# A change to a kernel

A Trainium2 kernel in raw Bass for eight cores. Each change is traced through the code before it is run; then its result is given, and at the end why.

## The reference

~~~python
import numpy as np
import jax
import jax.numpy as jnp
def _softmax(x, axis=-1):
    return jax.nn.softmax(x, axis=axis)
def _gelu(x):
    return jax.nn.gelu(x, approximate=True)
def _silu(x):
    return jax.nn.silu(x)
def _sigmoid(x):
    return jax.nn.sigmoid(x)
def _layernorm(x, axis=-1, eps=1e-5):
    m = jnp.mean(x, axis=axis, keepdims=True)
    v = jnp.var(x, axis=axis, keepdims=True)
    return (x - m) / jnp.sqrt(v + eps)
def _scatter_add(tgt, idx, src, axis=0):
    return tgt.at[idx].add(src)
def _segment_sum(src, seg, n):
    return jax.ops.segment_sum(src, seg, n)
kernel_name = 'mk_seq_preln_d1_jaxref_1024_16c090'
def setup_inputs(seed: int = 0):
    np.random.seed(seed)
    _w = jnp.asarray
    def _L0_attn_setup():
        import jax, jax.numpy as jnp
        import numpy as np
        HEADS = 16
        def fenwick_mask(T):
            m = np.zeros((T, T), dtype=bool)
            for i in range(T):
                j = i + 1
                while j <= T:
                    m[i, j - 1] = True
                    j += j & -j
                step = 1
                while i - step >= 0:
                    m[i, i - step] = True
                    step *= 2
            m &= np.tril(np.ones((T, T), dtype=bool))
            return jnp.asarray(m)
        key = jax.random.key(seed)
        ks = jax.random.split(key, 4)
        B, T, C = (2, 2048, 1024)
        x = jax.random.normal(ks[0], (B, T, C), dtype=jnp.float32)
        W_qkv = jax.random.normal(ks[1], (C, 3 * C), dtype=jnp.float32) * C ** (-0.5)
        b_qkv = jnp.zeros((3 * C,), dtype=jnp.float32)
        W_proj = jax.random.normal(ks[2], (C, C), dtype=jnp.float32) * C ** (-0.5)
        b_proj = jnp.zeros((C,), dtype=jnp.float32)
        return {'x': x, 'W_qkv': W_qkv, 'b_qkv': b_qkv, 'W_proj': W_proj, 'b_proj': b_proj}
    _L0_attn_in = _L0_attn_setup()
    def _L0_ffn_setup():
        import jax, jax.numpy as jnp
        import numpy as np
        D_MODEL = 1024
        M = 64
        INNER = 16
        key = jax.random.key(seed)
        ks = jax.random.split(key, 9)
        def init(k, shape, fan_in):
            bound = 1.0 / np.sqrt(fan_in)
            return jax.random.uniform(k, shape, jnp.float32, -bound, bound)
        x = jax.random.normal(ks[0], (16, 4096, D_MODEL), dtype=jnp.float32)
        Win = init(ks[1], (D_MODEL, M), D_MODEL)
        bin_ = init(ks[2], (M,), D_MODEL)
        W1 = init(ks[3], (M, INNER), 1)
        b1 = init(ks[4], (M, INNER), 1)
        W2 = init(ks[5], (M, INNER), INNER)
        b2 = init(ks[6], (M,), INNER)
        Wout = init(ks[7], (M, D_MODEL), M)
        bout = init(ks[8], (D_MODEL,), M)
        return {'x': x, 'Win': Win, 'bin_': bin_, 'W1': W1, 'b1': b1, 'W2': W2, 'b2': b2, 'Wout': Wout, 'bout': bout}
    _L0_ffn_in = _L0_ffn_setup()
    _d = {
        "L0_attn_x": _L0_attn_in["x"],
        "L0_attn_W_qkv": _L0_attn_in["W_qkv"],
        "L0_attn_b_qkv": _L0_attn_in["b_qkv"],
        "L0_attn_W_proj": _L0_attn_in["W_proj"],
        "L0_attn_b_proj": _L0_attn_in["b_proj"],
        "L0_ffn_Win": _L0_ffn_in["Win"],
        "L0_ffn_bin_": _L0_ffn_in["bin_"],
        "L0_ffn_W1": _L0_ffn_in["W1"],
        "L0_ffn_b1": _L0_ffn_in["b1"],
        "L0_ffn_W2": _L0_ffn_in["W2"],
        "L0_ffn_b2": _L0_ffn_in["b2"],
        "L0_ffn_Wout": _L0_ffn_in["Wout"],
        "L0_ffn_bout": _L0_ffn_in["bout"],
    }
    _x0 = _d["L0_attn_x"]
    _d["L0_attn_x"] = jax.random.normal(jax.random.fold_in(jax.random.key(seed), 1), (16, 2048, 1024), dtype=_x0.dtype)
    del _x0
    return _d
def reference(L0_attn_x, L0_attn_W_qkv, L0_attn_b_qkv, L0_attn_W_proj, L0_attn_b_proj, L0_ffn_Win, L0_ffn_bin_, L0_ffn_W1, L0_ffn_b1, L0_ffn_W2, L0_ffn_b2, L0_ffn_Wout, L0_ffn_bout):
    def _L0_attn_ref(x, W_qkv, b_qkv, W_proj, b_proj):
        import jax, jax.numpy as jnp
        import numpy as np
        HEADS = 16
        def fenwick_mask(T):
            m = np.zeros((T, T), dtype=bool)
            for i in range(T):
                j = i + 1
                while j <= T:
                    m[i, j - 1] = True
                    j += j & -j
                step = 1
                while i - step >= 0:
                    m[i, i - step] = True
                    step *= 2
            m &= np.tril(np.ones((T, T), dtype=bool))
            return jnp.asarray(m)
        B, T, C = x.shape
        H = HEADS
        Dh = C // H
        scale = Dh ** (-0.5)
        qkv = (x @ W_qkv + b_qkv).reshape(B, T, 3, H, Dh)
        qkv = jnp.transpose(qkv, (2, 0, 3, 1, 4))
        q, k, v = (qkv[0], qkv[1], qkv[2])
        attn = jnp.einsum('bhtd,bhsd->bhts', q, k) * scale
        mask = fenwick_mask(T)
        attn = jnp.where(mask[None, None], attn, -jnp.inf)
        attn = jax.nn.softmax(attn, axis=-1)
        out = jnp.einsum('bhts,bhsd->bhtd', attn, v)
        out = jnp.transpose(out, (0, 2, 1, 3)).reshape(B, T, C)
        return out @ W_proj + b_proj
    def _L0_ffn_ref(x, Win, bin_, W1, b1, W2, b2, Wout, bout):
        import jax, jax.numpy as jnp
        import numpy as np
        D_MODEL = 1024
        M = 64
        INNER = 16
        s = jnp.einsum('btd,dm->btm', x, Win) + bin_
        h = jax.nn.relu(s[..., None] * W1 + b1)
        g = jnp.einsum('btmh,mh->btm', h, W2) + b2
        out = jnp.einsum('btm,md->btd', g, Wout) + bout
        return out
    x = L0_attn_x
    x = x + _L0_attn_ref(_layernorm(x, axis=-1), L0_attn_W_qkv, L0_attn_b_qkv, L0_attn_W_proj, L0_attn_b_proj)
    x = x + _L0_ffn_ref(_layernorm(x, axis=-1), L0_ffn_Win, L0_ffn_bin_, L0_ffn_W1, L0_ffn_b1, L0_ffn_W2, L0_ffn_b2, L0_ffn_Wout, L0_ffn_bout)
    return x
~~~

## The kernel

This version passes the check below. Parts that the changes do not touch are left out, as marked.

~~~python
import contextlib
import numpy as np
import concourse.bass as bass
import concourse.mybir as mybir
from concourse.bass_utils import run_bass_kernel_spmd
F32 = mybir.dt.float32
BF16 = mybir.dt.bfloat16
AF = mybir.ActivationFunctionType
OP = mybir.AluOpType
T, CH, BPC, NCORE = 2048, 256, 2, 8
C, H = 1024, 16
TPC = CH // 128
NCH = T // CH
NDC = C // 128
NIDX = BPC * NCH
NTL = NIDX * TPC
# ... lines 17 to 33 left out
        while i - step >= 0:
            m[i, i - step] = True
            step *= 2
    m &= np.tril(np.ones((t, t), dtype=bool))
    return m
def qg_of(t):
    return t % (NCH * TPC)
def far_of(t):
    return [o for o in FAR if qg_of(t) * 128 >= o]
FARS = [sum(len(far_of(u)) for u in range(t)) for t in range(NTL + 1)]
# ... lines 44 to 51 stand in the diff
                 ("WO", z, 3), ("K", a, 0), ("PJ", b, 2), ("PJ", b, 3), ("K", a, 1), ("K", a, 2), ("K", a, 3),
                 ("V", a, 0), ("WI", b, 0), ("V", a, 1), ("V", a, 2), ("PJ", n, 0),
                 ("PJ", n, 1), ("W2", b, 0), ("V", a, 3)]
        late = [("V", NIDX - 1, 2), ("V", NIDX - 1, 3)] + [("K", 2, j) for j in range(4)]
        if n == 1:
            order = order[:14] + [("V", 2, 0), ("V", 2, 1), ("V", 2, 2), ("WI", 0, 0), ("V", 2, 3), ("PJ", 1, 0), ("PJ", 1, 1),
                                  ("W2", 0, 0)]
        jobs += [j for j in order if 0 <= j[1] < NIDX and j not in late]
    z = NIDX - 1
    jobs += [("WO", z - 2, 0), ("WO", z - 2, 1), ("V", z, 2), ("WO", z - 2, 2), ("V", z, 3), ("WO", z - 2, 3)]
    jobs += [("PJ", z - 1, 2), ("PJ", z - 1, 3), ("PJ", z, 0), ("PJ", z, 1), ("WI", z - 1, 0), ("PJ", z, 2), ("PJ", z, 3)]
    jobs += [("W2", z - 1, 0), ("WI", z, 0), ("WO", z - 1, 3), ("WI", z, 1), ("W2", z, 0), ("WO", z, 0), ("WO", z, 1)]
    jobs += [("W2", z, 1), ("WO", z, 2), ("WO", z, 3)]
    return jobs
JOBS = pool_jobs()
JOBNO = {j: k for k, j in enumerate(JOBS)}
def build_program():
# ... lines 69 to 83 left out
    def sbt(n, w, dt, p=128):
        return st.enter_context(nc.sbuf_tensor(n, [p, w], dt))
    def sem(n):
        return st.enter_context(nc.semaphore("m_" + n))
    def view(t, off, *dims):
        return bass.AP(t, off, [[t.shape[1], 128], *[list(d) for d in dims]])
    with st:
# ... lines 91 to 107 left out
        xn1 = sbt("s_xn1", TPC * C, BF16)
        xn2 = sbt("s_xn2", TPC * C, BF16)
        xT = sbt("s_xT", 2 * NDC * CH, BF16)
        xT2 = sbt("s_xT2", NDC * CH, BF16)
# ... lines 112 to 129 left out
        po = st.enter_context(nc.psum_tensor("p_o", [128, 3 * 512], F32))
        psc = [st.enter_context(nc.psum_tensor(f"p_sc{k}", [128, 512], F32)) for k in range(2)]
        pool3 = [st.enter_context(nc.psum_tensor(f"p_job{k}", [128, 512], F32)) for k in range(3)]
        BQ, BK, BV, BIN, B1, W1, W2C, B2 = 0, 8, 16, 24, 25, 33, 41, 49
        m_col, m_sm = sem("columns_in"), sem("bproj_in")
        m_id, m_eye, m_mk = sem("ident_in"), sem("eye_in"), sem("mask_in")
        m_wq, m_wk, m_wv = [[sem(f"{n}_in{p}") for p in range(4)] for n in ("wq", "wk", "wv")]
        m_wp = sem("wproj_in")
        m_wf, m_wu = sem("win_in"), sem("wout_in")
        m_dx = [[sem(f"x_in{k}{i}") for i in range(TPC)] for k in range(XR)]
        m_dy = [[sem(f"y_out{k}{i}") for i in range(TPC)] for k in range(XR)]
        m_x1t, m_x2t = [sem(f"xT_in{i}") for i in range(TPC)], [sem(f"xT2_in{i}") for i in range(TPC)]
        m_ott = sem("oT_in")
        m_x1, m_q, m_k, m_v = sem("x1"), sem("q"), sem("k"), sem("v")
        m_sc, m_pv, m_fs, m_fa = sem("scores"), sem("pv"), sem("far_scores"), sem("far_added")
# ... lines 145 to 150 stand in the diff
        m_gt, m_gtr = sem("g_tokens_copied"), sem("g_transposed")
        m_wie, m_h, m_w2e = sem("s_copied"), sem("hidden"), sem("g_copied")
        m_const, m_w2x, m_bvt, m_bpd = sem("const"), sem("w2_expanded"), sem("bv_columns"), sem("bproj_summed")
        m_bs1, m_mv1, m_n1 = sem("ln1_bn"), sem("ln1_mv"), sem("ln1_norm")
        m_bs2, m_mv2, m_n2 = sem("ln2_bn"), sem("ln2_mv"), sem("ln2_norm")
        m_ke, m_pad, m_e = sem("k_copied"), sem("q_padded"), sem("far_qk")
        m_qz = [sem(f"q_padded_in{i}") for i in range(TPC)]
        m_mask, m_rc, m_on = sem("masked"), sem("o_recip"), sem("o_norm")
        m_r1, m_r2 = sem("resid1"), sem("resid2")
        m_ltr, m_lta, m_ltd, m_hd = sem("last_tr"), sem("last_act"), sem("last_dve"), sem("hidden_dve")
        m_xb, m_fv = sem("x_bias"), sem("far_values")
# ... lines 162 to 169 left out
            return xbuf[:, o:o + 512]
        def vslot(t):
            return (t % (RING * TPC)) * VA_W
        def far_set(t, j, w0, w):
            if t < NTL - 3 or t % 2 == 0:
                return tmp[:, j * VA_W + w0:j * VA_W + w0 + w]
            if t == NTL - 3:
                return (bpb[:, :].bitcast(BF16), xn1, xT)[j][:, w0:w0 + w]
            return qT[:, w0:w0 + w] if j == 2 else ebuf[:, j * VA_W + w0:j * VA_W + w0 + w]
        def kcol(dc, t):
# ... lines 180 to 185 stand in the diff
                return m_r1, 4 * c + j + 1
            if k == "BP":
                return m_bpd, j + 1
            s, per = {"X1": (m_x1e, 2), "V": (m_ve, 4), "WI": (m_wie, 1),
                      "W2": (m_w2e, 1), "WO": (m_r2, 4)}[k]
            return s, per * c + j + 1
        def x1t(c):
            return (xT2, 0) if c == 2 else (xT, (c % 2) * NDC * CH)
        def x2t(c):
# ... lines 195 to 201 stand in the diff
                return [*[po[:, b * 512:(b + 1) * 512] for b in range(3)], psc[1]][:3 if k == "V" else 4]
            return []
        def bank_of(k, c, j):
            if j < len(first_banks(k, c)):
                return first_banks(k, c)[j]
            if k == "WO" and c == NIDX - 2 and j < 3:
                return po[:, j * 512:(j + 1) * 512]
            return pool3[JOBNO[(k, c, j)] % 3]
        block = st.enter_context(nc.Block())
        @block.sync
        def _(sp):
# ... lines 213 to 220 left out
                sp.wait_ge(m_r2, 4 * c + 2 * i + 2)
                sp.dma_start(dram(d_y, c, i), x_tile(c, i)).then_inc(m_dy[c % XR][i], 16)
            for i in range(TPC):
                load_x(0, i)
            sp.dma_start(col[:, :], d_col).then_inc(m_col, 16)
            for i in range(TPC):
                load_x(1, i)
            sp.wait_ge(m_wq[3], 16)
            for i in range(TPC):
                load_x(2, i)
# ... lines 231 to 237 stand in the diff
                t, o = x1t(c)
                sp.dma_start_transpose(view(t, o + i * 128, (CH, NDC), (1, 128)),
                                       xn1[:, i * C:(i + 1) * C]).then_inc(m_x1t[i], 16)
            def x2_t(c, i):
                sp.wait_ge(m_n2, 2 * c + i + 1)
                if c > 1:
                    sp.wait_ge(m_wi, c)
                else:
                    sp.wait_ge(m_v, 4 + 8 * c)
                t, o = x2t(c)
                sp.dma_start_transpose(view(t, o + i * 128, (CH, NDC), (1, 128)),
                                       xn2[:, i * C:(i + 1) * C]).then_inc(m_x2t[i], 16)
            def o_t(t):
                sp.wait_ge(m_on, t + 1)
                if t:
                    sp.wait_ge(m_pj, 2 * t)
                sp.dma_start_transpose(view(oT, 0, (128, NDC), (1, 128)), obuf[:, 0:C]).then_inc(m_ott, 16)
            def pad_q(c, i):
                z0 = i * NDC * 256
                sp.wait_ge(m_qe, 8 * c + 8)
                sp.wait_ge(m_sc, 8 * (TPC * (c - 1) + i + 1))
                for k in range(2):
                    p = slice(64 * k, 64 * k + 64)
# ... lines 261 to 268 stand in the diff
                    x2_t(n - 1, 0)
                if prev2:
                    store_y(n - 2, 0)
                if prev:
                    o_t(TPC * n - 1)
                if prev2 and n - 2 + XR < NIDX:
                    load_x(n - 2 + XR, 0)
                if prev2:
                    store_y(n - 2, 1)
                if prev2 and n - 2 + XR < NIDX:
# ... lines 279 to 283 left out
                for i in range(TPC):
                    if n == 0:
                        load_x(3, i)
                    elif ahead:
                        x1_t(n + 2, i)
                pad_q(n + 1, 1)
            z = NIDX - 1
# ... lines 291 to 295 left out
            sp.dma_start_transpose(view(tmp, 0, (128, NDC), (1, 128)), obuf[:, 0:C]).then_inc(m_ott, 16)
# ... lines 297 to 305 left out
            for k in range(XR):
                for i in range(TPC):
                    last = 16 if (k, i) == (z % XR, 1) else 0
                    sp.wait_ge(m_dy[k][i], 16 * (NIDX // XR) + last)
        @block.gpsimd
        def _(pool):
# ... lines 312 to 325 left out
            for p in range(4):
                qkv_part(2, p, m_wv[p])
# ... lines 328 to 331 left out
                pool.wait_ge(m_n1, 2 * c + i + 1)
                for g in range(4):
                    xq = x_half(TPC * c + i, g // 2)[:, (g % 2) * 256:(g % 2) * 256 + 256]
                    pool.tensor_add(xq, xq, bpb[:, g * 256:(g + 1) * 256]).then_inc(m_xb)
            def far_values(t):
                offs = far_of(t)
                for j, o in enumerate(offs):
                    if j == 0:
                        pool.wait_ge(m_fx, FART[t + 1])
                        if t == NTL - 3:
# ... lines 342 to 348 stand in the diff
                            for i in range(TPC):
                                pool.wait_ge(m_qz[i], 32 * (NIDX - 1))
                        elif FART[t]:
                            pool.wait_ge(m_fa, FART[t])
                    v0 = vslot(t - o // 128)
                    for g in range(4):
                        w0 = g * 4 * SLOT
                        pool.tensor_mul(far_set(t, j, w0, 4 * SLOT), vaug[:, v0 + w0:v0 + w0 + 4 * SLOT],
                                        view(sct, (t % TPC) * 48 + j * 16 + 4 * g, (1, 4), (0, SLOT))).then_inc(m_fv)
                if len(offs) == 3 and t < NTL - 2:
# ... lines 359 to 366 left out
            for n in range(NIDX):
# ... lines 368 to 372 left out
                if n and n + 2 < NIDX:
                    for i in range(TPC):
                        add_bias(2 * n if n < 3 else n + 2, i)
        @block.vector
        def _(dve):
            def ln1_stats(c, i):
                dve.wait_ge(m_dx[c % XR][i], 16 * (c // XR + 1))
                for g in range(2):
                    dve.bn_stats(bs1[:, 12 * i + 6 * g:12 * i + 6 * g + 6],
                                 x_half(TPC * c + i, g)).then_inc(m_bs1)
                dve.wait_ge(m_bs1, 4 * c + 2 * i + 2)
# ... lines 384 to 393 stand in the diff
                z0 = i * NDC * 256
                dve.wait_ge(m_qe, 8)
                for k in range(2):
                    p = slice(64 * k, 64 * k + 64)
                    dst = qZ[p, z0:z0 + NDC * 256].rearrange("p (d z q) -> p d z q", d=NDC, z=2)[:, :, k, :]
                    src = qT[p, :].rearrange("p (d i q) -> p d i q", d=NDC, i=TPC)[:, :, i, :]
                    op = dve.tensor_copy(dst, src)
                op.then_inc(m_pad)
            def far_qk(t, j):
                offs = far_of(t)
# ... lines 404 to 410 left out
                dve.tensor_mul(view(ebuf, (e % 3) * C, (128, NDC), (1, 128)),
                               view(qT, (t % TPC) * 128, (CH, NDC), (1, 128)),
                               view(kT, kcol(0, u), (RING * CH, NDC), (1, 128))).then_inc(m_e)
# ... lines 414 to 418 left out
            def o_norm(t):
# ... lines 420 to 422 left out
                dve.reciprocal(view(rec, 0, (6, 3), (1, 6)), view(po, 64, (512, 3), (SLOT, 6))).then_inc(m_rc)
# ... lines 424 to 426 left out
                dve.tensor_tensor(view(obuf, 0, (384, 3), (64, 6), (1, 64)),
                                  view(po, 0, (512, 3), (SLOT, 6), (1, 64)),
                                  view(rec, 0, (6, 3), (1, 6), (0, 64)), OP.mult).then_inc(m_on)
            def resid1(t, g):
# ... lines 431 to 434 left out
                dve.tensor_tensor(x_half(t, g), bank_of("PJ", c, 2 * i + g)[:, :], x_half(t, g),
# ... lines 436 to 448 left out
            def resid2(c, j):
                dve.wait_ge(m_wo, 4 * c + j + 1)
                h = x_half(TPC * c + j // 2, j % 2)
                dve.tensor_tensor(h, bank_of("WO", c, j)[:, :], h, OP.add).then_inc(m_r2)
# ... lines 453 to 464 left out
            dve.memset(view(vaug, 64, (SLOT, RING * TPC * H), (1, 1)), 1.0)
            dve.memset(view(vaug, 65, (SLOT, RING * TPC * H), (1, 1)), 0.0).then_inc(m_const)
            for i in range(TPC):
                ln1_stats(1, i)
            for i in range(TPC):
                ln1_norm(1, i)
            dve.memset(qZ[:, :], 0.0).then_inc(m_const)
            dve.wait_ge(m_col, 16)
            dve.tensor_copy(view(hid, 0, (128, NDC), (1, 128)), view(col, BV, (1, NDC), (0, 128))).then_inc(m_bvt)
            dve.wait_ge(m_const, 4)
            pad_first(0)
            pad_first(1)
            for i in range(TPC):
# ... lines 478 to 483 stand in the diff
                prev, prev2 = n >= 1, n >= 2
                for s in range(16):
                    if s == 2 and prev:
                        o_norm(TPC * n - 1)
                    if s == 10:
                        o_norm(TPC * n)
                    if s == 4 and n == 0:
                        dve.wait_ge(m_ve, 3)
                        dve.memset(view(po, 1024 + 4 * SLOT, (1, 2 * SLOT)), 1.0).then_inc(m_const)
                    mask_p(16 * n + s)
# ... lines 494 to 502 left out
                        resid2(n - 2, 0)
                        resid2(n - 2, 1)
                    if s in (2, 3) and prev2:
                        resid2(n - 2, s)
                    if s in (4, 5, 6) and nxt:
                        far_qk(TPC * (n + 1), s - 4)
                    if s in (5, 6) and prev:
                        resid1(TPC * n - 1, s - 5)
                    if s == 8 and prev:
# ... lines 512 to 518 stand in the diff
                            dve.tensor_tensor(bpb[:, g * 512:(g + 1) * 512], bank_of("BP", 0, g)[:, :],
                                              bpb[:, g * 512:(g + 1) * 512], OP.add).then_inc(m_bpd)
                    if s == 11 and nxt:
                        far_qk(TPC * (n + 1) + 1, 0)
                    if n and s in (11, 12) and ahead:
                        ln1_norm(n + 2, s - 11)
                    if s == 12 and nxt:
                        far_qk(TPC * (n + 1) + 1, 1)
                        far_qk(TPC * (n + 1) + 1, 2)
                    if s in (13, 14):
                        resid1(TPC * n, s - 13)
            def last_copy(k, dst):
                dve.wait_ge(m_ltr, 2 * k + 2)
                dve.tensor_copy(dst, psc[1][:, :].bitcast(BF16)[:, 0:512].rearrange("p (d q) -> p d q", d=4)).then_inc(m_ltd)
# ... lines 533 to 542 left out
            z, t = NIDX - 1, NTL - 1
# ... lines 544 to 572 left out
            last_copy(0, view(tmp, VA_W + 512, (128, 4), (1, 128)))
# ... lines 574 to 580 left out
            last_copy(1, view(xT2, 4 * CH + 128, (CH, 4), (1, 128)))
# ... lines 582 to 589 left out
        def _(act):
            def ln1_rstd(c):
                act.wait_ge(m_mv1, 2 * c + 2)
                act.activation(lv1[:, :], view(mv1, 1, (2, TPC)), AF.Ln, bias=1e-5, scale=1.0).then_inc(m_lv1)
# ... lines 594 to 604 left out
            def x1_copy(c, i):
                act.wait_ge(m_x1, 2 * c + i + 1)
                act.activation(view(xT, (c % 2) * NDC * CH + i * 128, (CH, NDC), (1, 128)),
                               as_bf16(bank_of("X1", c, i)), AF.Copy).then_inc(m_x1e)
            def q_copy(c, j):
# ... lines 610 to 617 left out
                for k in range(2):
                    d = 2 * j + k
                    act.activation(qT[:, d * CH:(d + 1) * CH], bank_of("Q", c, j)[:, k * CH:(k + 1) * CH],
                                   AF.Identity, bias=col[:, BQ + d:BQ + d + 1], scale=1.0).then_inc(m_qe)
            def k_copy(c, j):
                act.wait_ge(m_k, 4 * c + j + 1)
                for k in range(2):
                    d = 2 * j + k
                    k0 = kcol(d, TPC * c)
                    act.activation(kT[:, k0:k0 + CH], bank_of("K", c, j)[:, k * CH:(k + 1) * CH], AF.Identity,
                                   bias=col[:, BK + d:BK + d + 1], scale=1.0).then_inc(m_ke)
            def v_copy(c, j):
                i, g = j // 2, j % 2
                t = TPC * c + i
                act.wait_ge(m_v, 4 * c + j + 1)
                if c and FARV[t - TPC]:
                    act.wait_ge(m_fv, 4 * FARV[t - TPC])
                if c and len(far_of(t - TPC)) == 3:
                    act.wait_ge(m_fv, 4 * FARV[t - TPC] + 4)
                act.activation(view(vaug, vslot(t) + g * 8 * SLOT, (SLOT, 8), (1, 64)),
                               bank_of("V", c, j)[:, 0:512].rearrange("p (h w) -> p h w", h=8), AF.Copy).then_inc(m_ve)
            def exp_p(s):
# ... lines 640 to 643 left out
                act.activation(pm[:, (s % 4) * 512:(s % 4) * 512 + w], psc[s % 2][:, 0:w], AF.Exp,
                               bias=-8.0, scale=0.125).then_inc(m_exp)
            def far_exp(t):
# ... lines 647 to 652 left out
                act.activation(sct[:, i * 48:i * 48 + w], po[:, 1024 + FAR0 + i * 48:1024 + FAR0 + i * 48 + w],
                               AF.Exp, bias=-8.0, scale=0.125).then_inc(m_fx)
            def s_copy(c):
                act.wait_ge(m_wi, c + 1)
                act.wait_ge(m_gtr, c)
                act.activation(sdup[:, :], bank_of("WI", c, 0)[:, 0:CH], AF.Identity, bias=col[:, BIN:BIN + 1],
                               scale=1.0).then_inc(m_wie)
            def s_tokens(c):
# ... lines 661 to 663 left out
                act.activation(view(sdup, 0, (128, TPC), (64, 2), (1, 64)),
                               view(bank_of("WI", c, 0), 0, (64, TPC), (0, 2), (1, 64)), AF.Copy).then_inc(m_st)
            def s_channels(c):
                act.wait_ge(m_str, c + 1)
                act.activation(sdup[:, :], bank_of("WI", c, 0)[:, :].bitcast(BF16)[:, 512:512 + CH], AF.Identity,
                               bias=col[:, BIN:BIN + 1], scale=1.0).then_inc(m_wie)
            def g_tokens(c):
                act.wait_ge(m_w2, c + 1)
                act.activation(sdup[:, 0:128], bank_of("W2", c, 0)[:, 0:128], AF.Copy).then_inc(m_gt)
            def g_channels(c):
# ... lines 674 to 676 left out
                act.activation(gaug[0:64, :], bank_of("W2", c, 0)[0:64, :].bitcast(BF16)[:, 512:512 + CH],
# ... lines 678 to 685 left out
            def g_copy(c):
# ... lines 687 to 689 left out
                act.activation(gaug[0:64, :], bank_of("W2", c, 0)[0:64, 0:CH], AF.Identity,
# ... lines 691 to 696 left out
            ln1_rstd(1)
            for i in range(TPC):
                x1_copy(1, i)
            act.wait_ge(m_col, 16)
            for c in range(2):
                for j in range(4):
                    q_copy(c, j)
            ln1_rstd(2)
            for c in range(2):
                for j in range(4):
# ... lines 707 to 715 stand in the diff
            k_copy(2, 3)
            for j in range(4):
                v_copy(0, j)
            for n in range(NIDX - 1):
# ... lines 720 to 727 stand in the diff
                        q_copy(n + 1, s)
                    if s == 7 and prev:
                        ln2_rstd(TPC * n - 1)
                    if s in (4, 7, 8, 9) and n > 1:
                        k_copy(n + 1, (4, 7, 8, 9).index(s))
                    if s == 10 and n > 1:
                        v_copy(n + 1, 0)
                    if s == 11 and nxt:
                        if ahead and n:
                            ln1_rstd(n + 2)
# ... lines 738 to 740 left out
                        if n > 1:
                            v_copy(n + 1, 1)
                    if s == 12:
# ... lines 744 to 747 left out
                        if n > 1 and n + 1 < NIDX - 1:
                            v_copy(n + 1, 2)
# ... lines 750 to 754 left out
                    if s == 15:
                        if prev:
                            g_tokens(n - 1)
                        if n > 1 and n + 1 < NIDX - 1:
                            v_copy(n + 1, 3)
# ... lines 760 to 762 left out
            def last_copy(k, dst):
                act.wait_ge(m_ltr, 2 * k + 1)
                act.activation(dst, psc[0][:, :].bitcast(BF16)[:, 0:512].rearrange("p (d q) -> p d q", d=4),
                               AF.Copy).then_inc(m_lta)
            def s_tile(c, i):
                act.wait_ge(m_wi, c + i + 1)
                act.activation(sdup[:, i * 128:(i + 1) * 128], bank_of("WI", c, i)[:, 0:128], AF.Identity,
# ... lines 770 to 776 left out
            def g_tile(c, i):
                act.wait_ge(m_w2, c + i + 1)
                act.activation(gaug[0:64, i * 128:(i + 1) * 128], bank_of("W2", c, i)[0:64, 0:128], AF.Identity,
                               bias=col[0:64, B2:B2 + 1], scale=1.0).then_inc(m_w2e)
            z, t = NIDX - 1, NTL - 1
            for s in range(16):
                exp_p(16 * z + s)
                if s in (3, 6):
                    v_copy(z, 2 + s // 6)
            ln2_rstd(t - 2)
            last_copy(0, view(tmp, VA_W, (128, 4), (1, 128)))
# ... lines 788 to 797 left out
            last_copy(1, view(xT2, 128, (CH, 4), (1, 128)))
# ... lines 799 to 806 left out
        def _(pe):
            taken = []
            def take(k, c, j):
                no = len(taken)
                assert JOBS[no] == (k, c, j), (JOBS[no], k, c, j)
                pe.wait_ge(*copied(JOBS[no - 3] if no >= 3 else ("K", 0, no)))
                taken.append((k, c, j))
                return pool3[no % 3]
            def transposes(b, src, o):
                for d in range(NDC):
                    t = pe.transpose(b[:, :].bitcast(BF16)[:, d * 128:(d + 1) * 128],
# ... lines 818 to 825 stand in the diff
                    if kind == "K" and p == 0:
                        pe.wait_ge(m_qe, 8 * c + 2 * j + 2)
                    for k in range(2):
                        for d in (2 * p, 2 * p + 1):
                            w = d * 3 * C + w0 + (2 * j + k) * 128
                            x0 = (c * NDC + d) * CH
                            t = pe.matmul(b[:, k * CH:(k + 1) * CH], wqkv[:, w:w + 128], xT[:, x0:x0 + CH],
                                          start=(k == 0 and d == 0), stop=(k == 1 and d == NDC - 1))
                    if p == 3:
                        t.then_inc(m_done)
            def first_v(p):
                for j in range(3):
                    i, g = j // 2, j % 2
                    b = bank_of("V", 0, j)
                    if p == 0:
                        pe.wait_ge(m_ke, 8 + 2 * j + 2)
                    for d in (2 * p, 2 * p + 1):
                        w = d * 3 * C + 2 * C + g * 512
                        t = pe.matmul(b, xT[:, d * CH + i * 128:d * CH + i * 128 + 128], wqkv[:, w:w + 512],
                                      start=(d == 0), stop=(d == NDC - 1))
                    if p == 3:
# ... lines 847 to 855 stand in the diff
                        w = d * 3 * C + w0 + (2 * j + k) * 128
                        x0 = o + d * CH
                        t = pe.matmul(b[:, k * CH:(k + 1) * CH], wqkv[:, w:w + 128], xt[:, x0:x0 + CH],
                                      start=(k == 0 and d == 0), stop=(k == 1 and d == NDC - 1))
                t.then_inc(m_done)
            def q(c, j):
                qk("Q", m_q, 0, c, j)
            def k(c, j):
                qk("K", m_k, C, c, j)
            def v(c, j):
                i, g = j // 2, j % 2
                b = take("V", c, j)
                xt, o = x1t(c)
                for d in range(NDC):
                    x0 = o + d * CH + i * 128
                    w = d * 3 * C + 2 * C + g * 512
                    t = pe.matmul(b[:, :], xt[:, x0:x0 + 128], wqkv[:, w:w + 512], start=(d == 0),
                                  stop=(d == NDC - 1))
                t.then_inc(m_v)
            def scores(s):
# ... lines 876 to 887 left out
                for d in range(nd):
                    k0 = kcol(hp, t - d)
                    m = pe.matmul(psc[s % 2][:, d * 256:(d + 1) * 256], kT[:, k0:k0 + 128], qZ[:, z0:z0 + 256],
                                  start=(d == 0), stop=(d == nd - 1))
                m.then_inc(m_sc)
            def pv(s):
                t, hp = s // 8, s % 8
                nd = min(2, qg_of(t) + 1)
                pe.wait_ge(m_mask, s + 1)
                if hp == 0:
                    pe.wait_ge(m_ve, 2 * t + 2)
                    if t:
                        pe.wait_ge(m_on, t)
                    else:
                        pe.wait_ge(m_const, 5)
                if hp == 6 and t % TPC and t + TPC < NTL and FART[t + TPC + 1]:
                    pe.wait_ge(m_fx, FART[t + TPC + 1])
                for hh in range(2):
                    h = 2 * hp + hh
                    o0 = (h // HPB) * 512 + (h % HPB) * SLOT
                    for d in range(nd):
                        p0 = (s % 4) * 512 + d * 256 + hh * 128
                        v0 = vslot(t - d) + h * SLOT
                        m = pe.matmul(po[:, o0:o0 + SLOT], pm[:, p0:p0 + 128], vaug[:, v0:v0 + SLOT],
                                      start=(h % HPB == 0 and d == 0),
                                      stop=(not far_of(t) and (h % HPB == HPB - 1 or h == H - 1)
                                            and d == nd - 1))
                m.then_inc(m_pv)
            def far_scores(t):
                offs = far_of(t)
                for j in range(len(offs)):
# ... lines 919 to 924 left out
                    for d in range(NDC):
                        o0 = 1024 + FAR0 + (t % TPC) * 48 + j * 16 + 2 * d
                        e0 = (e % 3) * C + d * 128
                        m = pe.matmul(po[:, o0:o0 + 2], ebuf[:, e0:e0 + 128], bo[:, :], start=True, stop=True)
                    m.then_inc(m_fs)
            def far_add(t):
# ... lines 931 to 934 left out
                for j in range(n):
                    for b in range(3):
                        w = min(HPB, H - b * HPB) * SLOT
                        m = pe.matmul(po[:, b * 512:b * 512 + w], ident[:, :], far_set(t, j, b * HPB * SLOT, w),
                                      start=False, stop=(j == n - 1))
                m.then_inc(m_fa)
            def proj(t, g, oT=oT):
                b = take("PJ", t // TPC, 2 * (t % TPC) + g)
# ... lines 943 to 949 left out
            def bproj(g):
                b = take("BP", 0, g)
# ... lines 952 to 956 left out
            def w_in(c):
                b = take("WI", c, 0)
                pe.wait_ge(m_x2t[0], 16 * (c + 1))
                pe.wait_ge(m_x2t[1], 16 * (c + 1))
                for d in range(NDC):
                    m = pe.matmul(b[:, 0:CH], win[:, d * 128:(d + 1) * 128], xT2[:, d * CH:(d + 1) * CH],
                                  start=(d == 0), stop=(d == NDC - 1))
                m.then_inc(m_wi)
            def w_2(c):
                b = take("W2", c, 0)
# ... lines 967 to 971 left out
            def w_in_tokens(c):
                b = take("WI", c, 0)
# ... lines 974 to 981 left out
            def s_transposes(c):
                pe.wait_ge(m_st, c + 1)
                b = bank_of("WI", c, 0)[:, :].bitcast(BF16)
# ... lines 985 to 987 left out
            def w_2_tokens(c):
                b = take("W2", c, 0)
# ... lines 990 to 997 left out
            def g_transposes(c):
                pe.wait_ge(m_gt, c + 1)
                b = bank_of("W2", c, 0)[:, :].bitcast(BF16)
# ... lines 1001 to 1003 left out
            def w_out(c, j):
                i, g = j // 2, j % 2
                b = take("WO", c, j)
# ... lines 1007 to 1011 left out
            for i in range(TPC):
                x1(0, i)
            pe.wait_ge(m_x1e, 2)
            for _ in range(WARM):
                pe.matmul(psc[1][:, :], ident[:, :], xT[:, 0:512], start=True, stop=True)
# ... lines 1017 to 1019 left out
            for i in range(TPC):
                x1(1, i)
            pe.wait_ge(m_wq[2], 16)
            first_qk("Q", m_q, 0, 0, 2)
            pe.wait_ge(m_x1e, 4)
            for p in range(3):
                first_qk("Q", m_q, 0, 1, p)
            pe.wait_ge(m_wq[3], 16)
            first_qk("Q", m_q, 0, 0, 3)
            first_qk("Q", m_q, 0, 1, 3)
            for p in range(4):
# ... lines 1031 to 1052 stand in the diff
                for s in range(0 if n else 4, 16):
                    S = 16 * n + s
                    scores(S)
                    if s == 15 and prev:
                        if n == 1:
                            pe.wait_ge(m_w2x, 1)
                            pe.wait_ge(m_wu, 16)
                        w_2_tokens(n - 1)
                    if S < 8:
                        for u in {4: (0,), 5: (1, 2), 6: (3,), 7: (4, 5)}[S]:
                            pv(u)
                    elif s not in (2, 10):
                        pv(S - 2)
# ... lines 1066 to 1068 left out
                        if prev2:
                            w_out(n - 2, 0)
                            w_out(n - 2, 1)
                    if s == 1:
                        if prev:
                            far_add(TPC * n - 1)
                        if nxt and n:
                            q(n + 1, 1)
                    if s in (2, 3):
                        if nxt and n:
# ... lines 1079 to 1086 stand in the diff
                        pv(S - 2)
                    if s in (5, 6) and prev:
                        proj(TPC * n - 1, s - 5)
                    if s == 9:
                        far_add(TPC * n)
# ... lines 1092 to 1106 stand in the diff
                            w_in_tokens(n - 1)
                        if nxt:
                            far_scores(TPC * (n + 1))
                            if n > 1:
                                v(n + 1, 1)
                    if s == 12:
                        if prev:
                            s_transposes(n - 1)
                        if n and n + 1 < NIDX - 1:
                            v(n + 1, 2 if n > 1 else 3)
# ... lines 1117 to 1120 left out
                    if s == 15:
                        if n > 1 and n + 1 < NIDX - 1:
# ... lines 1123 to 1125 left out
            def last_transposes(k, src, o):
                for h in range(2):
                    for d in range(4):
                        t = pe.transpose(psc[h][:, :].bitcast(BF16)[:, d * 128:(d + 1) * 128],
                                         src[:, o + (4 * h + d) * 128:o + (4 * h + d + 1) * 128], ident[:, :])
                    t.then_inc(m_ltr)
            def w_in_tile(c, i):
                b = take("WI", c, i)
                for d in range(NDC):
                    m = pe.matmul(b[:, 0:128], win[:, d * 128:(d + 1) * 128],
                                  xT2[:, d * CH + i * 128:d * CH + (i + 1) * 128], start=(d == 0),
# ... lines 1137 to 1142 left out
            def w_out_half(c, j):
                i, g = j // 2, j % 2
                b = take("WO", c, j)
                pe.matmul(b[:, :], gaug[:, i * 128:(i + 1) * 128], wout[:, g * 512:(g + 1) * 512], start=True,
                          stop=True).then_inc(m_wo)
            def last_proj(g):
                b = take("PJ", z, 2 + g)
# ... lines 1150 to 1158 left out
            def w_2_tile(c, i):
                b = take("W2", c, i)
# ... lines 1161 to 1167 left out
            z, t = NIDX - 1, NTL - 1
            S = 16 * z
            scores(S)
            pv(S - 2)
# ... lines 1172 to 1174 left out
            pv(S - 1)
# ... lines 1176 to 1179 left out
            pv(S)
            scores(S + 4)
            pv(S + 1)
            scores(S + 5)
            w_out(z - 2, 2)
            pv(S + 2)
            scores(S + 6)
            v(z, 3)
            pv(S + 3)
            scores(S + 7)
            w_out(z - 2, 3)
            pv(S + 4)
            scores(S + 8)
            pv(S + 5)
            scores(S + 9)
            pv(S + 6)
            pv(S + 7)
# ... lines 1197 to 1201 left out
            for s in range(8, 12):
                pv(S + s)
                scores(S + s + 4)
            proj(t - 1, 0, tmp)
            for s in range(12, 16):
                pv(S + s)
# ... lines 1208 to 1216 left out
            for j in range(3):
                pe.wait_ge(m_w2e, z)
                pe.matmul(po[:, j * 512:(j + 1) * 512], gaug[:, (j // 2) * 128:(j // 2 + 1) * 128],
# ... lines 1220 to 1278 left out
~~~

## The check

Each version is built for the chip and then run in the instruction-level simulator with its race detector on. The run must end, and the outputs must be finite and agree with the reference within bounds. A version can fail by a data race, a semaphore race, a deadlock, NaN or inf, wrong values, a read of memory that it has not written, or a refusal by the build. The simulator fills memory that was never written with NaN and refuses most reads of bytes that still belong to an earlier tile.

## Change 1, to the kernel above

~~~diff
--- before.py
+++ after.py
@@ -44,8 +44,8 @@
 FART = [sum(len(far_of(u)) > 0 for u in range(t)) for t in range(NTL + 1)]
 FARV = [sum(len(far_of(u)) + (len(far_of(u)) == 3 and u < NTL - 2) for u in range(t)) for t in range(NTL + 1)]
 def pool_jobs():
-    jobs = [("K", 2, j) for j in range(4)] + [("V", 0, 3)] + [("V", 1, j) for j in range(4)]
-    jobs += [("BP", 0, 0), ("BP", 0, 1), ("PJ", 0, 0), ("PJ", 0, 1)]
+    jobs = [("X1", 2, 0), ("X1", 2, 1)] + [("K", 2, j) for j in range(4)] + [("V", 0, 3)] + [("V", 1, j) for j in range(3)]
+    jobs += [("BP", 0, 0), ("BP", 0, 1), ("PJ", 0, 0), ("PJ", 0, 1), ("V", 1, 3)]
     for n in range(1, NIDX - 1):
         a, b, z = n + 1, n - 1, n - 2
         order = [("Q", a, 0), ("WO", z, 0), ("WO", z, 1), ("Q", a, 1), ("Q", a, 2), ("WO", z, 2), ("Q", a, 3),
@@ -145,6 +145,7 @@
         m_pj, m_bp = sem("proj"), sem("bproj_mm")
         m_wi, m_w2, m_wo = sem("win"), sem("w2"), sem("wout")
         m_lv1, m_rs1, m_lv2, m_rs2 = sem("ln1_log"), sem("ln1_rstd"), sem("ln2_log"), sem("ln2_rstd")
+        m_x1d = sem("xT_copied_dve")
         m_x1e, m_qe, m_ve = sem("xT_copied"), sem("q_copied"), sem("v_copied")
         m_exp, m_fx = sem("exp"), sem("far_exp")
         m_st, m_str = sem("s_tokens_copied"), sem("s_transposed")
@@ -180,6 +181,8 @@
             return dc * RING * CH + (t % (RING * TPC)) * 128
         def copied(job):
             k, c, j = job
+            if (k, c) == ("X1", 2):
+                return m_x1d, j + 1
             if k in ("Q", "K"):
                 return (m_qe if k == "Q" else m_ke), 8 * c + 2 * j + 2
             if k == "PJ":
@@ -195,7 +198,7 @@
             return (xT, 0) if c == 0 else (xT2, 0)
         def first_banks(k, c):
             if k == "X1":
-                return [pool3[0], pool3[1]] if c == 0 else [psc[1], po[:, 0:512]]
+                return [[pool3[0], pool3[1]], [psc[1], po[:, 0:512]], []][c]
             if k in ("Q", "K") and c == 0:
                 return [*pool3, psc[0]]
             if (k in ("Q", "K") and c == 1) or (k, c) == ("V", 0):
@@ -231,7 +234,7 @@
             sp.dma_start(bpb[:, :], d_bproj.unsqueeze(0).broadcast_to([128, C])).then_inc(m_sm, 16)
             def x1_t(c, i):
                 sp.wait_ge(m_n1, 2 * c + i + 1)
-                if i == 0 and c > 2:
+                if i == 0:
                     sp.wait_ge(m_v, 4 * (c - 1))
                     if c == 4:
                         sp.wait_ge(m_wi, 1)
@@ -261,8 +264,6 @@
                     dst = qZ[p, z0:z0 + NDC * 256].rearrange("p (d z q) -> p d z q", d=NDC, z=2)[:, :, k, :]
                     src = qT[p, :].rearrange("p (d i q) -> p d i q", d=NDC, i=TPC)[:, :, i, :]
                     sp.dma_start(dst, src).then_inc(m_qz[i], 16)
-            for i in range(TPC):
-                x1_t(2, i)
             for n in range(NIDX - 1):
                 ahead, prev, prev2 = n + 2 < NIDX, n >= 1, n >= 2
                 if prev:
@@ -342,7 +343,7 @@
                             pool.wait_ge(m_xb, 4 * NTL)
                             pool.wait_ge(m_v, 4 * (NIDX - 1))
                             for i in range(TPC):
-                                pool.wait_ge(m_x1t[i], 16 * (NIDX - 2))
+                                pool.wait_ge(m_x1t[i], 16 * (NIDX - 3))
                         elif t == NTL - 2:
                             pool.wait_ge(m_fa, FART[t - 1])
                         elif t == NTL - 1:
@@ -384,10 +385,10 @@
                 dve.bn_aggr(mv1[:, 2 * i:2 * i + 2], bs1[:, 12 * i:12 * i + 12]).then_inc(m_mv1)
             def ln1_norm(c, i):
                 dve.wait_ge(m_rs1, c + 1)
-                if c in (1, 2):
+                if c in (1, 2, 3):
                     dve.wait_ge(m_x1, 2 * (c - 1) + i + 1)
-                if c > 2:
-                    dve.wait_ge(m_x1t[i], 16 * (c - 2))
+                if c > 3:
+                    dve.wait_ge(m_x1t[i], 16 * (c - 3))
                 dve.tensor_scalar(xn1[:, i * C:(i + 1) * C], x_tile(c, i), mv1[:, 2 * i:2 * i + 1],
                                   rs1[:, i:i + 1], OP.subtract, OP.mult).then_inc(m_n1)
             def pad_first(i):
@@ -478,6 +479,10 @@
                 ln1_stats(2, i)
             for i in range(TPC):
                 ln1_norm(2, i)
+            for i in range(TPC):
+                dve.wait_ge(m_x1, 4 + i + 1)
+                dve.tensor_copy(view(xT2, i * 128, (CH, NDC), (1, 128)),
+                                bank_of("X1", 2, i)[:, :].bitcast(BF16).rearrange("p (d q) -> p d q", d=NDC)).then_inc(m_x1d)
             dve.wait_ge(m_mk, 16)
             for n in range(NIDX - 1):
                 nxt, ahead = n + 1 < NIDX, n + 2 < NIDX
@@ -512,7 +517,7 @@
                         ln2_norm(TPC * n - 1)
                     if n and s in (7, 10) and ahead:
                         ln1_stats(n + 2, (7, 10).index(s))
-                    if s == 10 and n == 0:
+                    if s == 11 and n == 0:
                         dve.wait_ge(m_sm, 16)
                         for g in range(2):
                             dve.wait_ge(m_bp, g + 1)
@@ -707,9 +712,9 @@
                     k_copy(c, j)
             act.wait_ge(m_const, 3)
             k_copy(2, 0)
-            k_copy(2, 1)
             exp_p(0)
             exp_p(1)
+            k_copy(2, 1)
             k_copy(2, 2)
             exp_p(2)
             exp_p(3)
@@ -720,8 +725,8 @@
                 nxt, ahead, prev = n + 1 < NIDX, n + 2 < NIDX, n >= 1
                 for s in range(0 if n else 4, 16):
                     exp_p(16 * n + s)
-                    if n == 0 and s in (4, 5, 6, 7):
-                        v_copy(1, s - 4)
+                    if n == 0 and s in (4, 6, 8, 15):
+                        v_copy(1, (4, 6, 8, 15).index(s))
                     if n == 1 and s in (7, 8, 9, 12):
                         v_copy(2, (7, 8, 9, 12).index(s))
                     if s in (0, 1, 2, 3) and nxt and n:
@@ -818,8 +823,9 @@
                                      src[:, o + d * 128:o + (d + 1) * 128], ident[:, :])
                 return t
             def x1(c, i):
+                b = take("X1", c, i) if c == 2 else bank_of("X1", c, i)
                 pe.wait_ge(m_n1, 2 * c + i + 1)
-                transposes(bank_of("X1", c, i), xn1, i * C).then_inc(m_x1)
+                transposes(b, xn1, i * C).then_inc(m_x1)
             def first_qk(kind, m_done, w0, c, p):
                 for j in range(4):
                     b = bank_of(kind, c, j)
@@ -847,9 +853,11 @@
                         t.then_inc(m_v)
             def qk(kind, m_done, w0, c, j):
                 b = take(kind, c, j)
-                if j == 0:
-                    pe.wait_ge(m_x1t[0], 16 * (c - 1))
-                    pe.wait_ge(m_x1t[1], 16 * (c - 1))
+                if j == 0 and c == 2:
+                    pe.wait_ge(m_x1d, 2)
+                elif j == 0:
+                    pe.wait_ge(m_x1t[0], 16 * (c - 2))
+                    pe.wait_ge(m_x1t[1], 16 * (c - 2))
                 xt, o = x1t(c)
                 for k in range(2):
                     for d in range(NDC):
@@ -1031,22 +1039,25 @@
                 pe.wait_ge(m_wk[p], 16)
                 first_qk("K", m_k, C, 0, p)
                 first_qk("K", m_k, C, 1, p)
+            for i in range(TPC):
+                x1(2, i)
             pe.wait_ge(m_const, 3)
-            k(2, 0)
-            k(2, 1)
             pe.wait_ge(m_wv[0], 16)
             first_v(0)
+            k(2, 0)
             scores(0)
             scores(1)
-            k(2, 2)
+            k(2, 1)
             pe.wait_ge(m_wv[1], 16)
             first_v(1)
+            k(2, 2)
             scores(2)
             scores(3)
+            pe.wait_ge(m_wv[2], 16)
+            first_v(2)
             k(2, 3)
-            for p in (2, 3):
-                pe.wait_ge(m_wv[p], 16)
-                first_v(p)
+            pe.wait_ge(m_wv[3], 16)
+            first_v(3)
             v(0, 3)
             for n in range(NIDX - 1):
                 nxt, prev, prev2 = n + 1 < NIDX, n >= 1, n >= 2
@@ -1079,8 +1090,8 @@
                             q(n + 1, s)
                         if prev2:
                             w_out(n - 2, s)
-                    if n == 0 and s in (4, 5, 6, 7):
-                        v(1, s - 4)
+                    if n == 0 and s in (4, 6, 8, 15):
+                        v(1, (4, 6, 8, 15).index(s))
                     if n == 1 and s in (7, 8, 9):
                         v(2, s - 7)
                     if s == 2:
@@ -1092,15 +1103,15 @@
                     if s in (4, 7, 8, 9) and n > 1:
                         k(n + 1, (4, 7, 8, 9).index(s))
                     if s == 10:
+                        if n > 1:
+                            v(n + 1, 0)
+                        pv(S - 2)
+                    if s == 11:
                         if n == 0:
                             pe.wait_ge(m_wp, 16)
                             pe.wait_ge(m_bvt, 1)
                             bproj(0)
                             bproj(1)
-                        if n > 1:
-                            v(n + 1, 0)
-                        pv(S - 2)
-                    if s == 11:
                         if prev:
                             if n == 1:
                                 pe.wait_ge(m_wf, 16)
~~~

### Trace

1. The hunks in order.
 - `pool_jobs`: X1(2,0) and X1(2,1) lead the list, and V(1,3) moves behind PJ(0,1). This sets the pool3 bank rotation.
 - New semaphore `m_x1d`. `copied` gains an X1 chunk 2 case, and `first_banks("X1",2)` is `[]`.
 - SP: the `m_v` wait in `x1_t` is now for every c, and the two `x1_t(2, i)` calls go.
 - Pool: the `m_x1t` target becomes `16 * (NIDX - 3)`.
 - DVE: `ln1_norm` thresholds change, two copies PSUM to xT2 are added, and the bias sum moves from s=10 to s=11.
 - ACT: `k_copy(2,1)` goes behind `exp_p(1)`, and the V(1,*) copies move to s=4,6,8,15.
 - PE: `x1` takes a pool bank for c=2, `qk` thresholds change, the start is reordered, v(1,*) moves to s=4,6,8,15, and bproj moves to s=11.

2. Job numbers: X1(2,0)=0, X1(2,1)=1, K(2,0..3)=2..5, V(0,3)=6, V(1,0..2)=7..9, BP=10,11, PJ(0,0..1)=12,13, V(1,3)=14. PE takes x1(2,0), x1(2,1), k(2,0), k(2,1), k(2,2), k(2,3), v(0,3), then v(1,0) at s=4, v(1,1) at 6, v(1,2) at 8, and bproj 0,1 at 11. The PJ(0,*) calls are in unprinted lines; DVE takes their results at `if s in (13, 14): resid1(TPC * n, s - 13)`. With them at 13 and 14, v(1,3) at s=15 meets number 14, so the assert holds.

3. Bank reuse. Takes 0,1,2 wait `copied(("K", 0, no))`, giving `m_ke` 2, 4, 6, and K(0,0..2) did occupy pool3[0..2].
 - Take 3 (K(2,1), pool3[0]) waits `m_x1d` 1; take 4 waits `m_x1d` 2.
 - Take 5 waits `m_ke` 18; takes 6,7,8 wait `m_ke` 20, 22, 24; take 9 waits `m_ve` 4.
 - Takes 10,11,12 wait `m_ve` 5, 6, 7; takes 13,14 wait `m_bpd` 1, 2.
 - Take 15, Q(2,0), waits on PJ(0,0); take 17 waits `m_ve` 8.
 Each value is the last reader of that bank. Fifteen jobs instead of thirteen rotate all later banks, but `take` and `bank_of` both use the number modulo 3, so the pair stays consistent.

4. The new copy. `bank_of("X1", 2, i)` gives pool3[0] and pool3[1], where `transposes(b, xn1, i * C)` wrote eight blocks of 128 bf16, the whole 2 KiB. The source is 1024 bf16 seen as [128,8,128]; the destination is `view(xT2, i * 128, (CH, NDC), (1, 128))`, also [128,8,128]. VectorE may read PSUM in any dtype at element alignment by the Trainium skill's PSUM page, and the output is SBUF. The waits `4 + i + 1` are 5 and 6; `m_x1` counts (0,0),(0,1),(1,0),(1,1),(2,0),(2,1) as 1..6. The operand is legal and written first. PE's next job writes pool3[2] while DVE reads [0] and [1], so no bank collision arises.

5. Does anything read xT2 too early, or overwrite it too early? k(2,0) waits `m_x1d` 2 before its matmuls; q(2,0) waits it again; v(2,*) comes later on PE. The first DMA over xT2 is x2_t(1), behind `m_v` 4+8=12, that is after V(2,3). The PSUM page states that matmuls complete in program order, so the reads of chunk 2 are over.

6. xn1 reuse. `ln1_norm(2,i)` waits `m_x1` 3+i, the transposes of chunk 1. `ln1_norm(3,i)` waits 5+i, the PE transposes of chunk 2. `ln1_norm(4,i)` waits `m_x1t` 16, which is now chunk 3's DMA. For c=15 the wait is 192, chunk 14, the twelfth DMA. Pool's 16*13=208 covers chunks 3 to 15. `qk` waits 16*(c-2): 16 for c=3, 208 for c=15. All shifted counts agree. One DMA per semaphore is in flight, because the next norm waits for the previous transpose.

7. The removed SP calls. Could a later SP instruction have leaned on them? pad_q(1,0) has its own `m_qe` 16 and `m_sc` 8; load_x(3) fills a slot of its own; x1_t(3) waits `m_v` 8, so V(1,3), now at s=15, has finished reading the xT half that chunk 3 overwrites. x1_t(3) is issued in SP's n=1 pass, and nothing in PE's n=0 pass needs it.

8. Can the start deadlock? PE x1(2,0) needs `m_n1` 5. DVE gets there through pad_first (`m_qe` 8), x loads and `m_rs1` 3; ACT issues ln1_rstd(2) after the sixteen q copies and before any k copy. `m_ke` 2 and 4 come from K matmuls that PE issued earlier. PE then waits in first_v(0) for `m_ke` 10, 12, 14, copies of K(1,0..2) with matmuls already issued. k(2,0) needs `m_ke` 6 and `m_x1d` 2; the DVE copies need only x1(2,*). No cycle.

9. The ACT/PE interleaving. ACT: k_copy(2,0), exp 0, exp 1, k_copy(2,1), k_copy(2,2), exp 2, exp 3, then k_copy(2,3). PE: k(2,0), scores 0,1, k(2,1), k(2,2), scores 2,3, k(2,3). The same order on both, so ACT never waits for something PE issues behind a result of a later ACT instruction. k(2,3) needs `m_ke` 18, from the first of these. The waits of `scores` are left out; psc[1] held K(1,3), needing `m_ke` 16. The old takes ahead of scores gave only `m_ke` 2 and 4, so the move removes no wait that protected that bank; first_v(0) now adds 14.

10. The n=0 loop. v_copy(1,j) on ACT sits at the same s as v(1,j) on PE, after exp_p(s), whose scores(s) PE issues first. V(1,2) needs `m_ve` 4, copied before the loop. At s=11 PE does pv(9) (mask 10, DVE at s=9), then bproj, needing `m_ve` 5 and 6 from ACT at s=4 and 6. DVE at s=11 does mask_p(11) first, whose scores PE has issued, then waits `m_bp`. far_scores(2) follows bproj on PE and its far_qk(2,*) run at DVE s=4..6; far_qk(3,0) follows the bias sum on DVE, and PE can reach far_scores(2) without it. V(1,3) at s=15 needs `m_bpd` 2, from DVE at s=11. No cycle.

11. Is V chunk 1 late for a reader? pv for t=2 starts at S=18 and waits `m_ve` 6; t=3 waits 8. ACT finishes V(1,3) in n=0. The FARV waits are skipped, since `FARV[0]` is 0, and for t=3 far_of(0) holds no offset, so `FARV[1]` is 0, and far_of(1) cannot hold three offsets. An offset reaching tile 3 belongs to t≥5 if offsets start at 256, with far_exp after this copy on ACT's FIFO; the FAR list is not printed.

12. Accumulation groups. Putting k(2,*) between parts of first_v opens groups in pool3 while V(0,*) stays open in po. The zero region is one bank, so `start` in pool3 leaves the bits of po. The scores in psc are separate too.

13. Nothing printed fails. The riskiest access is the reuse of pool3[0] by K(2,1) right after DVE reads it, together with the read of xT2 by k(2,0); `return m_x1d, j + 1` closes the first and `pe.wait_ge(m_x1d, 2)` the second. What remains is any unprinted wait on `m_x1t` with an old count. The forecast is a pass.

Verdict before the run: it passes the check (chance of passing: 84 in 100).

### Result

The version passed the check. It also gave the right result on a Trainium2 chip.

## Why change 1 passed

A near version produced NaN or inf:

~~~text
NonfiniteError: p_sc1 has 250 nan elements, 0.19073486328125%
~~~

From that version to this one:

~~~diff
--- before.py
+++ after.py
@@ -199,5 +199,5 @@
         def first_banks(k, c):
             if k == "X1":
-                return [pool3[0], pool3[1]] if c == 0 else [psc[1], po[:, 0:512]]
+                return [[pool3[0], pool3[1]], [psc[1], po[:, 0:512]], []][c]
             if k in ("Q", "K") and c == 0:
                 return [*pool3, psc[0]]
~~~

The place most easily broken is the bank from which DVE reads the transposed chunk 2. PE writes through `b = take("X1", c, i) if c == 2 else bank_of("X1", c, i)`, which gives pool3[0] and pool3[1] for jobs 0 and 1. DVE reads `bank_of("X1", 2, i)`, and `bank_of` consults `first_banks` before the job number. The `[]` for c = 2 in `return [[pool3[0], pool3[1]], [psc[1], po[:, 0:512]], []][c]` sends that lookup on to `pool3[JOBNO[(k, c, j)] % 3]`, the same two banks.

The near version's line returned `[psc[1], po[:, 0:512]]` for c = 2, so PE wrote pool3[0] while DVE read psc[1]. The wait on `m_x1` was met but covered another bank. By the code psc[1] still held K(1,3): k(2,0), ahead of scores(1), waits for both copies.

The message fits. 0.19073486328125% of 131072, which is 128 × 1024 bf16 elements, is 250. Reading fp32 sums as bf16 makes each low half an arbitrary pattern, and about 1 in 256 of 65536 would be NaN, about 256. The message names `p_sc1`, and 131072 bf16 elements is the whole bank that this copy reads; the one line that differs changes the lookup only for c = 2, which in the printed code only this copy uses. That the content was K(1,3) is derived from the code. The rule is in the code: writer and reader must resolve to one bank. The near version on a chip: not run.

The trace in hindsight. Step 4 decided it: it evaluated `bank_of("X1", 2, i)` as pool3[0] and pool3[1], the banks the transposes wrote, though the `[]` that makes this so is mentioned only in step 1, and step 13 named other accesses as riskiest. Step 4 is false in "PE's next job writes pool3[2] while DVE reads": k(2,0) waits `m_x1d` 2, so its matmuls start only after both copies; the conclusion that no bank collides still holds. Step 9 is false in "first_v(0) now adds 14": `first_v(0)` already stood before `scores(0)` in the old order, so `m_ke` 14 was waited for there before as well. The other counts hold when recomputed. Steps 2 (PJ placement), 7 (the x slot), 9 (the waits in `scores`) and 11 (FAR offsets) rested partly on left-out lines. The simulator pass settles the doubt about unprinted `m_x1t` counts for the simulator; the chip gave the right result in its run.

To carry over. When a job moves from a fixed bank to a rotating pool, evaluate the lookup on the reader's side for the moved index, including any table consulted first, and compare it with the bank the writer takes; a correct semaphore wait does not show that the banks agree.
